# A change to a kernel

A Trainium2 kernel in Tile. Each change is traced through the code before it is run; then its result is given, and at the end why.

## The inputs

From the reference program:

~~~python
kernel_name = 'mk_seq_preln_d2_jaxref_r4_0e266a'
~~~

The reference program's inputs, by name, type and shape:

~~~text
L0_attn_x: float32 [1, 4096, 256]
L0_attn_Wk: float32 [64, 256]
L0_attn_Wv: float32 [64, 256]
L0_attn_Wq: float32 [64, 256]
L0_attn_fast_alpha: float32 []
L0_attn_slow_alpha: float32 []
L0_attn_nm_w1: float32 [128, 64]
L0_attn_nm_b1: float32 [128]
L0_attn_nm_w2: float32 [64, 128]
L0_attn_nm_b2: float32 [64]
L0_attn_ir_w1: float32 [64, 256]
L0_attn_ir_b1: float32 [64]
L0_attn_ir_w2: float32 [1, 64]
L0_attn_ir_b2: float32 [1]
L0_attn_pw: float32 [3, 256]
L0_attn_Wo: float32 [256, 64]
L0_attn_norm_w: float32 [64]
L0_ffn_w_router: float32 [256, 8]
L0_ffn_w1: float32 [8, 256, 1024]
L0_ffn_b1: float32 [8, 1024]
L0_ffn_w2: float32 [8, 1024, 256]
L0_ffn_b2: float32 [8, 256]
L1_attn_time_decay: float32 [256]
L1_attn_time_first: float32 [256]
L1_attn_W_tm: float32 [256, 768]
L1_attn_g1: float32 [256]
L1_attn_b1: float32 [256]
L1_attn_tmk: float32 [1, 1, 256]
L1_attn_tmv: float32 [1, 1, 256]
L1_attn_tmr: float32 [1, 1, 256]
L1_attn_W_cm: float32 [256, 1024]
L1_attn_W_cp: float32 [1024, 256]
L1_attn_g2: float32 [256]
L1_attn_b2: float32 [256]
L1_attn_cmk: float32 [1, 1, 256]
L1_attn_cmr: float32 [1, 1, 256]
L1_ffn_w1_w: float32 [1024, 256]
L1_ffn_w1_s: float32 [1024]
L1_ffn_w2_w: float32 [1024, 256]
L1_ffn_w2_s: float32 [1024]
L1_ffn_h1_w: float32 [1024, 1024]
L1_ffn_h1_s: float32 [1024]
L1_ffn_h2_w: float32 [1024, 1024]
L1_ffn_h2_s: float32 [1024]
L1_ffn_w3_w: float32 [256, 1024]
L1_ffn_w3_s: float32 [256]
~~~

## The kernel

This version passes the check below. Parts that the changes do not touch are left out, as marked.

~~~python
from contextlib import ExitStack
import concourse.bass as bass
import concourse.tile as tile
from concourse import mybir
from concourse.masks import make_identity
from concourse._compat import with_exitstack
F32 = mybir.dt.float32
I32 = mybir.dt.int32
F32R = mybir.dt.float32r
AF = mybir.ActivationFunctionType
ALU = mybir.AluOpType
AX = mybir.AxisListType
P = 128
S = 4096
D = 256
# ... lines 16 to 30 left out
for _name, _w in [
    ("alpha", 2), ("ir_b1", 1), ("ir_b2", 1), ("nm_b1", 1), ("nm_b2", 1), ("norm_w", 1),
    ("b1e", NE * FF // P), ("wd", 2), ("wu", 2), ("g1", 2), ("b1", 2), ("g2", 2), ("b2", 2),
    ("tm", 6), ("cmk", 2), ("cmr", 2), ("s1", 8), ("s2", 8), ("sh1", 8), ("sh2", 8), ("s3", D),
# ... lines 35 to 39 left out
def mk_seq_kernel(ctx: ExitStack, tc: tile.TileContext, a: dict, out: bass.AP):
# ... lines 41 to 69 left out
        o, _ = _COLS[name]
        return vec[:rows, o + i : o + i + 1]
    def cols(name):
        o, w = _COLS[name]
        return vec[:, o : o + w]
# ... lines 75 to 95 left out
    o, _ = _COLS["ir_b1"]
# ... lines 97 to 112 left out
    def bcast(ap, shape):
        return ap.to_broadcast(shape)
    class Plan:
        def __init__(self, steps=()):
            self.steps = list(steps)
        def at(self, time, rank, step):
            self.steps.append((time, rank, len(self.steps), step))
        def run(self):
            for _, _, _, step in sorted(self.steps, key=lambda s: s[:3]):
                step()
    MIX, OUT, FEED, REST = range(4)
# ... lines 124 to 150 left out
    NF = FF // P
    a1 = ctx_a.enter_context(tc.tile_pool(name="a1", bufs=1))
    a2 = ctx_a.enter_context(tc.tile_pool(name="a2", bufs=2))
    al = cols("alpha")
# ... lines 155 to 164 left out
    with tc.tile_pool(name="pow", bufs=1) as tmp:
# ... lines 166 to 195 left out
    before = ac.tile([P, NE, NE], F32, name="before")
# ... lines 197 to 221 left out
    for r in range(2 * NE * S // (8 * P)):
        d, r = (xe_d, ys_d)[r * 8 * P // (NE * S)], r % (NE * S // (8 * P))
        nc.sync.dma_start(
            out=d[r * 8 * P : (r + 1) * 8 * P, :].rearrange("(p r) d -> p r d", r=8),
            in_=bcast(zero.unsqueeze(1), [P, 8, D]),
# ... lines 227 to 258 left out
        base=0, channel_multiplier=-1,
# ... lines 260 to 270 left out
    memory = {"ns": None, "n": 0}
# ... lines 272 to 277 left out
    def root(out, x, scale, eps):
        nc.vector.tensor_scalar(out, x, scale, eps, ALU.mult, ALU.add)
# ... lines 280 to 292 left out
    def project(b):
# ... lines 294 to 359 left out
        def gates():
# ... lines 361 to 364 left out
            nc.vector.tensor_tensor(kd, us, bcast(ndec.unsqueeze(1), [P, NT, 2]), ALU.mult)
# ... lines 366 to 375 left out
        def keys():
            kq = z["KQ"] = KQ[b % 2]
            nc.vector.tensor_tensor(
                kq[:, :, 0, :], y["kq"][:, :, 0, :], bcast(y["rn"][:, :, 0:1], [P, NT, DS]),
                ALU.mult,
            )
        def queries():
            nc.vector.tensor_tensor(
                z["KQ"][:, :, 2:, :], bcast(y["kq"][:, :, 1:2, :], [P, NT, 2, DS]),
                bcast(y["rn"][:, :, 1:2].unsqueeze(3), [P, NT, 2, DS]), ALU.mult,
            )
        def ends():
            z["ke"] = a2.tile([P, NT, 2, DS], F32, tag="ke", name=f"ke_{b}", bufs=3)
            nc.vector.tensor_tensor(
                z["ke"], bcast(z["KQ"][:, :, 0:1, :], [P, NT, 2, DS]),
                bcast(kend.unsqueeze(1).unsqueeze(3), [P, NT, 2, DS]), ALU.mult,
            )
        def starts():
            ly = z["LY"] = a2.tile([P, NT, 2, 2, P], F32, tag="LY0", name=f"LY0_{b}")
            nc.vector.tensor_tensor(
                ly[:, :, :, 1, :DS], bcast(z["KQ"][:, :, 0:1, :], [P, NT, 2, DS]),
                bcast(y["kd"].unsqueeze(3), [P, NT, 2, DS]), ALU.mult,
            )
        def values():
            nc.vector.tensor_tensor(
                z["LY"][:, :, :, 1, DS:], bcast(z["v"].unsqueeze(2), [P, NT, 2, DS]),
                bcast(z["us"].unsqueeze(3), [P, NT, 2, DS]), ALU.mult,
            )
        def logits():
# ... lines 405 to 408 left out
            nc.vector.tensor_tensor(z["pr"], lg, bcast(mx.unsqueeze(2), [P, NT, 3]), ALU.subtract)
        def exps():
            nc.scalar.activation(z["pr"], z["pr"], AF.Exp)
        def shares():
# ... lines 413 to 416 left out
            nc.vector.tensor_tensor(pr, pr, bcast(sm.unsqueeze(2), [P, NT, 3]), ALU.mult)
            z["cr"] = a2.tile([P, NT, 2], F32, tag="cr", name=f"cr_{b}", bufs=4)
            nc.vector.tensor_tensor(
                z["cr"], pr[:, :, 0:2], bcast(al.unsqueeze(1), [P, NT, 2]), ALU.mult
            )
        def overlaps():
# ... lines 423 to 427 left out
            nc.vector.tensor_tensor(
                cw, z["pr"][:, :, 0:2], bcast(oma.unsqueeze(1), [P, NT, 2]), ALU.mult
            )
            nc.vector.tensor_tensor(cw, cw, bcast(qd.unsqueeze(2), [P, NT, 2]), ALU.mult)
        for t, rank, fn in (
# ... lines 433 to 446 left out
        ):
            plan.at(4 * PACE * b + t, rank, fn)
    def factors(b, i):
# ... lines 450 to 471 left out
        def lower():
# ... lines 473 to 478 left out
            nc.vector.tensor_tensor(y["G"], bcast(y["pg"][:, 1:2, :], [P, 2, P]), cmask, ALU.mult)
# ... lines 480 to 559 left out
        for t, rank, fn in (
            (-13, MIX, flip), (-12.75, OUT, keep), (-12.5, OUT, decayed), (-9, MIX, gram),
            (-8.75, OUT, lower), (-6, MIX, lambda: turn(0)), (-5.75, OUT, lambda: keep_turn(0)),
            (26, MIX, flip_d), (26.25, OUT, keep_d), (31, MIX, write), (31.25, OUT, keep_write),
            (33, MIX, carry), (33.25, OUT, keep_carry), (34, MIX, read),
        ):
            plan.at(PACE * (NT * b + i) + t, rank, fn)
        for j in range(7):
            t = PACE * (NT * b + i) + 4 * j
            for f in range(2):
                plan.at(t + f / 2, FEED, lambda j=j, f=f: factor(j, f))
            plan.at(t + 1, OUT, lambda j=j: keep_factor(j))
            if j < 5:
                plan.at(t + 2.5, MIX, lambda j=j: turn(j + 1))
                plan.at(t + 2.75, OUT, lambda j=j: keep_turn(j + 1))
    def finish(b):
# ... lines 576 to 583 left out
        def scaled():
            y["o2"] = a1.tile([P, NT, 2, DS], F32, tag="o2", name=f"o2_{b}")
            nc.vector.tensor_tensor(
                y["o2"], z["pP"], bcast(z["cr"].unsqueeze(3), [P, NT, 2, DS]), ALU.mult
# ... lines 588 to 594 left out
        def spread():
            y["ub"] = a1.tile([P, NT, DS], F32, tag="ub", name=f"ub_{b}")
            nc.scalar.copy(y["ub"], bcast(y["er"].unsqueeze(2), [P, NT, DS]))
# ... lines 598 to 601 left out
        def updates():
            y["d0"] = a1.tile([DS, TB], F32, tag="d0", name=f"d0_{b}")
            nc.scalar.activation(y["d0"], y["pu"], AF.Identity, scale=-0.1, bias=one[:DS])
            y["d1"] = a1.tile([DS, TB], F32, tag="d1", name=f"d1_{b}")
            nc.vector.scalar_tensor_tensor(y["d1"], y["pu"], 0.1, z["nuT"], ALU.mult, ALU.mult)
        def neural():
            ns = z["ns"] = a2.tile([DS, TB], F32, tag="ns", name=f"ns_{b}")
            last = memory["ns"]
            nc.vector.tensor_tensor_scan(
                ns, y["d0"], y["d1"], 0.0 if last is None else last[:, TB - 1 : TB],
# ... lines 612 to 614 left out
        def reads():
            w2 = a1.tile([P, NT, 2, DS], F32, tag="w2", name=f"w2_{b}")
            nc.vector.tensor_tensor(
                w2, z["W"], bcast(z["cw"].unsqueeze(3), [P, NT, 2, DS]), ALU.mult
# ... lines 619 to 630 left out
        def add_neural():
            on = y["on"] = a1.tile([P, NT, DS], F32, tag="on", name=f"on_{b}")
            nc.vector.tensor_tensor(
                on, y["pn"], bcast(z["pr"][:, :, 2:3], [P, NT, DS]), ALU.mult
# ... lines 635 to 642 left out
        def norm_o():
            nc.vector.tensor_tensor(
                y["o"], y["o"], bcast(y["rm"].unsqueeze(2), [P, NT, DS]), ALU.mult
            )
        def flip_o():
            y["po"] = psb([DS, TB], f"po_{b}")
            for i in range(NT):
                nc.tensor.transpose(y["po"][:, i * P : (i + 1) * P], y["o"][:, i, :], ident)
        def keep_o():
            y["oT"] = a1.tile([DS, TB], F32, tag="oT", name=f"oT_{b}")
            nc.scalar.activation(
                y["oT"], y["po"], AF.Identity, scale=col("norm_w", rows=DS)
# ... lines 655 to 666 left out
        for t, rank, fn in (
# ... lines 668 to 674 left out
        ):
            plan.at(4 * PACE * b + t, rank, fn)
    def route(b):
# ... lines 678 to 707 left out
        def below():
# ... lines 709 to 711 left out
            nc.vector.tensor_tensor(
                y["pr"], y["pl"], bcast(mx.unsqueeze(2), [P, NT, NE]), ALU.subtract
# ... lines 714 to 716 left out
        def probs():
# ... lines 718 to 721 left out
            nc.vector.tensor_tensor(pr, pr, bcast(sm.unsqueeze(2), [P, NT, NE]), ALU.mult)
            y["pj"], y["pi"] = bcast(pr.unsqueeze(2), sh), bcast(pr.unsqueeze(3), sh)
        def equal():
            y["eq"] = a1.tile(sh, F32, tag="eq", name=f"eq_{b}")
            nc.vector.tensor_tensor(y["eq"], y["pj"], y["pi"], ALU.is_equal)
            nc.vector.tensor_tensor(y["eq"], y["eq"], bcast(before.unsqueeze(1), sh), ALU.mult)
# ... lines 728 to 745 left out
        def places():
# ... lines 747 to 752 left out
            nc.vector.tensor_tensor(
                sp, sel[:, :, bs, :], bcast(pos.unsqueeze(1), [P, 2, NT, NE]), ALU.mult
# ... lines 755 to 773 left out
            after = a2.tile([P, 2 * NT], F32, tag="after", name=f"after_{b}")
# ... lines 775 to 782 left out
        def entries():
            sn = [P, NSLOT, 2 * NT]
            y["en"] = a1.tile(sn, F32, tag="en", name=f"en_{b}")
            nc.vector.tensor_tensor(
                y["en"], bcast(y["nr"].unsqueeze(1), sn), bcast(sid.unsqueeze(2), sn), ALU.is_equal
            )
            nc.vector.tensor_tensor(
                y["en"], y["en"],
                bcast(y["sf"].rearrange("p q i -> p (q i)").unsqueeze(1), sn), ALU.mult,
# ... lines 792 to 806 left out
        def gates():
            sg = a2.tile([P, 2, NT, NE], F32, tag="sp", name=f"sg_{b}")
            nc.vector.tensor_tensor(
                sg, sel[:, :, bs, :], bcast(y["pr"].unsqueeze(1), [P, 2, NT, NE]), ALU.mult
            )
            nc.vector.tensor_reduce(gate[:, :, bs], sg, AX.X, ALU.add)
        for t, rank, fn in (
# ... lines 814 to 822 left out
        ):
            plan.at(4 * PACE * b + (ROUTE if b < NB - 1 else LAST) + t, rank, fn)
    def full_slots():
        y = {}
        def pick():
            sh, n = [P, NFULL, NE * NFULL], NE * NFULL
            full = a1.tile([P, NE, NFULL], F32, tag="full", name="full")
            nc.vector.tensor_tensor(full, bcast(run.unsqueeze(2), [P, NE, NFULL]), offs, ALU.subtract)
            nc.vector.tensor_scalar(full, full, float(SL), None, ALU.is_ge)
            full = full.rearrange("p e j -> p (e j)")
            rank = a1.tile([P, n], F32, tag="frank", name="frank")
            nc.vector.tensor_tensor_scan(rank, ones[:, :n], full, 0.0, ALU.mult, ALU.add)
            nc.vector.tensor_tensor(rank, rank, full, ALU.mult)
            at = a1.tile(sh, F32, tag="fat", name="fat")
            nc.vector.tensor_tensor(
                at, bcast(rank.unsqueeze(1), sh), bcast(sid[:, 1 : NFULL + 1].unsqueeze(2), sh),
                ALU.is_equal,
            )
            nc.vector.tensor_tensor(
                at, at, bcast(offs.rearrange("p e j -> p (e j)").unsqueeze(1), sh), ALU.mult
# ... lines 843 to 847 left out
            nc.vector.tensor_tensor(
                ge, bcast(y["off"][0:1].unsqueeze(2), [1, NFULL, NE]),
                bcast(ebase[0:1].unsqueeze(1), [1, NFULL, NE]), ALU.is_ge,
# ... lines 851 to 878 left out
        for t, rank, fn in (
            (25.2, REST, pick), (25.3, MIX, turn), (26, REST, marks), (26.5, MIX, before_),
            (27, REST, without),
        ):
            plan.at(4 * PACE * FULL + ROUTE + t, rank, fn)
    def gelu(out, x, bias):
        nc.scalar.activation(out, x, AF.Gelu_apprx_tanh, bias=bias)
    def full_slot(k, ups, downs):
        z = {}
        def tokens():
            z["e"] = nc.values_load(expk[0:1, k : k + 1], engines=[on.SP], min_val=0, max_val=NE - 1)
            z["row"] = nc.values_load(
                offk[0:1, k : k + 1], engines=[on.SP], min_val=0, max_val=NE * S - SL
            )
            if k < 2:
                if k == 0:
                    early["xg"] = a1.tile([P, NT, D], F32, tag="xn", name="xg_f")
                z["xg"] = early["xg"][:, NS2 * k : NS2 * (k + 1), :]
            else:
                z["xg"] = a1.tile([P, NS2, D], F32, tag=("vh", "hn")[k - 2], name=f"xg_f{k}")
            nc.sync.dma_start(
                out=z["xg"], in_=xe_d[bass.ds(z["row"], SL), :].rearrange("(i p) d -> p i d", p=P)
            )
# ... lines 902 to 951 left out
        def store():
# ... lines 953 to 955 left out
        plan.at(FULL_AT, REST, tokens)
# ... lines 957 to 960 left out
        plan.at(ups[0] - 1.5, OUT, keep)
        du, dd = (ups[1] - ups[0]) / NF, (downs[1] - downs[0]) / NF
        for h in range(NF):
            plan.at(ups[0] + du * h, FEED, lambda h=h: up(h))
            plan.at(ups[0] + du * (h + 1), OUT, lambda h=h: keep_up(h))
        for i in range(NS2):
            for q in range(NF // 2):
                plan.at(downs[0] + dd * (4 * i + q), FEED, lambda i=i, q=q: down(i, q))
            plan.at(downs[0] + dd * (4 * i + 4), OUT, lambda i=i: add(i))
        plan.at(downs[1] + 0.1, REST, store)
        return fetch, fetch2
    def table_end():
# ... lines 973 to 976 left out
        po = psb([1, NREST], "po_t")
        nc.tensor.matmul(po, ones[:, 0:1], slots[:, :NREST], start=True, stop=True)
        off = a1.tile([1, NREST], F32, tag="toff", name="off")
        nc.vector.tensor_copy(off, po)
# ... lines 981 to 983 left out
        nc.vector.tensor_tensor(
            ge, bcast(off.unsqueeze(2), sn), bcast(ebase[0:1].unsqueeze(1), sn), ALU.is_ge
# ... lines 986 to 993 left out
    NREST = NSLOT - NFULL
# ... lines 995 to 997 left out
    at = (
        ((END - 25, END - 17), (END - 17, END - 5)), ((END - 5, END + 3), (END + 3, END + 12.5)),
        ((END + 13, END + 21), (END + 21, END + 29)), ((END + 29, END + 37), (END + 37, END + 45)),
    )
# ... lines 1002 to 1029 left out
    def ff_check(plan, time, q):
# ... lines 1031 to 1044 left out
        for k, step in ((0, load), (9.5, differences)):
            plan.at(time + k, REST, step)
# ... lines 1047 to 1064 left out
    def experts(slots, last):
        plan = Plan()
        s0 = slots[0]
        def slot(s):
# ... lines 1069 to 1128 left out
            def store():
# ... lines 1130 to 1136 left out
            plan.at(base - NF + 1, OUT, keep)
            for h in range(NF):
                plan.at(base + h, FEED, lambda h=h: up(h))
                plan.at(base + h + 1, OUT, lambda h=h: keep_up(h))
            base += SLOT + (NF if s < last else 0)
            for i in range(NS2):
                for k in range(NF // 2):
                    plan.at(base + 4 * i + k, FEED, lambda i=i, k=k: down(i, k))
                plan.at(base + 4 * i + 4, OUT, lambda i=i: add(i))
            plan.at(base + NF, REST, store)
# ... lines 1147 to 1168 left out
    TC = 256
    NC = S // TC
    NI = TC // P
    mhalf = moe_c.tile([P, 2, NI], F32, name="mhalf")
# ... lines 1173 to 1176 left out
    def half_tanh(x):
        nc.scalar.activation(x, x, AF.Tanh, scale=0.5)
    def tokens(d, n):
        return d[n * TC : (n + 1) * TC, :].rearrange("(i p) d -> p i d", p=P)
# ... lines 1181 to 1192 left out
    def mixing(own, plan):
# ... lines 1194 to 1196 left out
        at = plan.at
        omt = cc.tile([P, 6], F32, name="omt")
        nc.vector.tensor_scalar(omt, cols("tm"), -1.0, 1.0, ALU.mult, ALU.add)
        omk = cc.tile([P, 2], F32, name="omk")
        nc.vector.tensor_scalar(omk, cols("cmk"), -1.0, 1.0, ALU.mult, ALU.add)
        omr = cc.tile([P, 2], F32, name="omr")
        nc.vector.tensor_scalar(omr, cols("cmr"), -1.0, 1.0, ALU.mult, ALU.add)
# ... lines 1204 to 1216 left out
        def normed(srcs, mv, rs, nm):
            y = c2.tile([P, NI, D], F32, tag="tok", name=nm)
# ... lines 1219 to 1223 left out
        def flipped(src, nm):
            pt = psb([P, 2, TC], nm)
            for c in range(2):
                for i in range(NI):
# ... lines 1228 to 1231 left out
        def fetch(n):
            z = zs[n]
            def load():
                if n == 0:
                    z["x"] = cc.tile([P, NI, D], F32, name="xt_0")
                else:
                    z["x"] = c2.tile([P, NI, D], F32, tag="x", name=f"xt_{n}", bufs=5)
                nc.sync.dma_start(out=z["x"], in_=tokens(x1_d, n))
            def gather(q, i):
                if q == 0 and i == 0:
                    z["yg"] = c1.tile([P, 2, NI, D], F32, tag="yg", name=f"yg_{n}")
                t = n * NI + i
# ... lines 1244 to 1249 left out
            for q in range(2):
                for i in range(NI):
                    at(base + WHEN["gathers"][2 * q + i], REST, lambda q=q, i=i: gather(q, i))
        def time_mix(n):
            z = zs[n]
            base = TURN * n
            def combine():
                x = z["xs"] = [z["x"][:, i, :] for i in range(NI)]
                for q in range(2):
                    for i in range(NI):
                        t = n * NI + i
# ... lines 1261 to 1266 left out
            def roots():
                rs = z["rs"] = c2.tile([P, 2, NI], F32, tag="rs_t", name=f"rs_t_{n}")
# ... lines 1269 to 1288 left out
            def keep_i():
                xiT = z["xiT"] = c2.tile([P, 2, TC], F32, tag="fT", name=f"xiT_{n}")
                for c in range(2):
                    nc.scalar.activation(
                        xiT[:, c, :], z["pi"][:, c, :], AF.Identity, scale=col("g1", c),
                        bias=col("b1", c),
                    )
            def share(j):
                z["xm", j] = c2.tile([P, 2, TC], F32, tag="xm", name=f"xm_{n}_{j}", bufs=1)
                for h in range(2):
                    nc.scalar.activation(
                        z["xm", j][:, h, :], z["xaT"][:, h, :TC], AF.Identity,
                        scale=omt[:, 2 * j + h : 2 * j + h + 1],
# ... lines 1302 to 1318 left out
            for rank, step in (
                (REST, combine), (REST, moments), (REST, roots), (REST, norm_a), (MIX, flip_a),
                (REST, keep_a), (REST, norm_i), (MIX, flip_i), (REST, keep_i),
            ):
                at(base + WHEN[step.__name__], rank, step)
# ... lines 1324 to 1327 left out
        def wkv(n):
# ... lines 1329 to 1339 left out
            def maxima():
                m = with_last("wm", "m")
                for h in range(2):
                    nc.vector.tensor_tensor_scan(
                        m[:, h, 1:], bcast(col("wd", h), [P, TC]), z["kvr", 0][:, h, :],
# ... lines 1345 to 1389 left out
            def weights():
                nc.scalar.activation(z["e1"], z["e1"], AF.Exp)
                nc.scalar.activation(z["d"], z["d"], AF.Exp, scale=-1.0)
# ... lines 1393 to 1431 left out
            for rank, step in (
# ... lines 1433 to 1435 left out
            ):
                at(base + WHEN[step.__name__], rank, step)
            for q in range(4):
                at(base + WHEN["invert"][q], REST, lambda q=q: invert(q))
        def channel_mix(n, turn):
            z = zs[n]
            base = TURN * turn
            def flip_back():
                if n == 0:
                    nc.scalar.copy(z["x2T"][:, :, 0:1], zs[NC - 1]["x2T"][:, :, TC : TC + 1])
                z["px"] = psc([P, NI, D], f"px2_{n}")
                for i in range(NI):
# ... lines 1448 to 1452 left out
            def moments():
                z["mv"] = stats([z["px"][:, i, :] for i in range(NI)], f"ln4_{n}", "c")
            def roots():
                z["rs"] = c2.tile([P, NI], F32, tag="rs_c", name=f"rs_c_{n}")
                root_of(z["rs"], z["mv"][:, :, 1])
            def norm():
                z["xn"] = normed(
                    [z["px"][:, i, :] for i in range(NI)], z["mv"], z["rs"], f"xc_{n}"
# ... lines 1461 to 1463 left out
            def keep():
                xnT = z["xnT"] = c2.tile([P, 2, TC], F32, tag="fT", name=f"xcT_{n}")
                for c in range(2):
                    nc.scalar.activation(
                        xnT[:, c, :], z["pc"][:, c, :], AF.Identity, scale=col("g2", c),
                        bias=col("b2", c),
                    )
            def shares():
                z["xk"] = c1.tile([P, 2, TC], F32, tag="xk", name=f"xk_{n}")
                z["rr"] = c1.tile([P, 2, TC], F32, tag="rr", name=f"rr_{n}")
                for t, w in ((z["rr"], omr), (z["xk"], omk)):
                    for c in range(2):
                        nc.scalar.activation(
                            t[:, c, :], z["x2T"][:, c, :TC], AF.Identity, scale=w[:, c : c + 1]
# ... lines 1478 to 1488 left out
            def mix(g, h):
                nc.vector.scalar_tensor_tensor(
                    z["k2"][:, g, h], z["pk", g, h], col("cmk", h),
                    bcast(z["xk"][:, h : h + 1, :], [P, 2, TC]), ALU.mult, ALU.add,
# ... lines 1493 to 1522 left out
            def flip_out():
                z["py"] = psb([P, NI, D], f"py_{n}")
                for i in range(NI):
# ... lines 1526 to 1532 left out
            for rank, name, step in (
                (MIX, "flip_back", flip_back), (REST, "moments_c", moments), (REST, "roots_c", roots),
                (REST, "norm_c", norm), (MIX, "flip_c", flip), (REST, "keep_c", keep),
                (REST, "shares", shares), (REST, "share_r", share_r), (OUT, "gate_r", gate_r),
                (REST, "gated_c", gated), (REST, "total_c", total), (MIX, "flip_out", flip_out),
                (REST, "result_c", result),
            ):
                at(base + WHEN[name], rank, step)
            for (g, h), t in zip(((0, 0), (0, 1), (1, 0), (1, 1)), WHEN["up"]):
                at(base + t, MIX, lambda g=g, h=h: up(g, h))
                for q, step in ((1, mix), (2, relu), (2, square)):
                    at(base + t + q, REST, lambda step=step, g=g, h=h: step(g, h))
# ... lines 1545 to 1554 left out
    def ff_split(own, plan):
        d2 = own.enter_context(tc.tile_pool(name="d2", bufs=2))
        at = plan.at
        TP = 2 * TC
        banks = [0]
        def psf(shape, name):
            banks[0] += 1
            if banks[0] % 4:
                return psa(shape, name)
            return ps.tile(shape, F32, tag="p", name=name, bufs=1)
        def halves(tag, shape, nm, bufs=None):
            return [
                d2.tile(shape, F32R, tag=f"{tag}{u}", name=f"{nm}_{u}", bufs=bufs) for u in ("hi", "lo")
            ]
        def product(pp, w, x, k, kk):
            for u in range(2):
                nc.tensor.matmul(
                    pp, w, x[u][:, k, :], start=(k == 0 and u == 0), stop=(k == kk - 1 and u == 1)
                )
        def pair(p, two, base):
            z = {"part": {}}
            def moments(g):
                n, x, _ = two[g]
                st = d2.tile([P, NI, 6], F32, tag="st", name=f"ln5_st_{n}", bufs=1)
                mv = z["mv"] = d2.tile([P, NI, 2], F32, tag="mv", name=f"ln5_mv_{n}", bufs=1)
                for i in range(NI):
                    nc.vector.bn_stats(out=st[:, i, :], in_=x()[:, i, :])
                    nc.vector.bn_aggr(out=mv[:, i, :], in_=st[:, i, :])
            def roots(g):
                z["rs"] = d2.tile([P, NI], F32, tag="rs", name=f"ln5_rs_{two[g][0]}", bufs=1)
                root_of(z["rs"], z["mv"][:, :, 1])
            def norm(g):
                n, x, _ = two[g]
                z["xn"] = d2.tile([P, NI, D], F32, tag="xn", name=f"xf_{n}", bufs=1)
                for i in range(NI):
                    nc.vector.tensor_scalar(
                        z["xn"][:, i, :], x()[:, i, :], z["mv"][:, i, 0:1], z["rs"][:, i : i + 1],
                        ALU.subtract, ALU.mult,
                    )
            def flip(g):
                z["pt"] = psf([P, 2, TC], f"xfT_{two[g][0]}")
                for c in range(2):
                    for i in range(NI):
                        nc.tensor.transpose(
                            z["pt"][:, c, i * P : (i + 1) * P],
                            z["xn"][:, i, c * P : (c + 1) * P], ident,
                        )
            def keep(g):
                if g == 0:
                    z["x"] = halves("x", [P, 2, TP], f"xf_p{p}", 1)
                hi, lo = (x[:, :, g * TC : (g + 1) * TC] for x in z["x"])
                nc.scalar.copy(hi, z["pt"])
                nc.vector.tensor_tensor(lo, z["pt"], hi.bitcast(F32), ALU.subtract)
            def fetch(q):
                w = d2.tile([P, FF], F32R, tag="part", name=f"part_{p}_{q}", bufs=4)
                if q < 4:
                    v = w.rearrange("p (i c n) -> p i c n", i=2, c=2)
                    cut = slice(2 * q * P, 2 * (q + 1) * P)
                    srcs = [(v[:, i], a[nm][:, cut]) for i, nm in enumerate(("w1T", "w2T"))]
                else:
                    if q < 4 + 2 * NF:
                        nm, j = ("h1T", "h2T")[(q - 4) // NF], (q - 4) % NF
                        src = a[nm][:, j * P : (j + 1) * P]
                    else:
                        j = q - 4 - 2 * NF
                        src = a["w3T"][j * FF // 2 : (j + 1) * FF // 2, :]
                    v = w.rearrange("p (c n) -> p c n", n=src.shape[1])
                    srcs = [(v, src)]
                z["part"][q] = v
                for o, src in srcs:
                    nc.gpsimd.dma_start(out=o, in_=src.rearrange("(c p) n -> p c n", p=P))
            def first(j):
                for i in range(2):
                    z["h0", j, i] = psf([P, TP], f"pf{i}_{p}_{j}")
                    for c in range(2):
                        product(
                            z["h0", j, i], z["part"][j // 2][:, i, c, (j % 2) * P : (j % 2 + 1) * P],
                            z["x"], c, 2,
                        )
            def layer(l, src, j, half):
                nm = ("sh1", "sh2")[l]
                if half == 0:
# ... lines 1637 to 1649 stand in the diff
            def act(nm, j):
                if j == 0:
                    z[nm] = halves("h", [P, NF, TP], f"{nm}_{p}")
                h = z[nm, "h", j] = d2.tile([P, TP], F32, tag="hf", name=f"hf_{nm}_{p}_{j}", bufs=3)
                if nm == "h0":
                    sl = d2.tile([P, TP], F32, tag="sl", name=f"sl_{p}_{j}")
                    nc.scalar.activation(sl, z["h0", j, 0], AF.Silu, scale=col("s1", j))
                    nc.vector.scalar_tensor_tensor(
                        h, z["h0", j, 1], col("s2", j), sl, ALU.mult, ALU.mult
                    )
                else:
                    nc.scalar.activation(h, z[nm, j], AF.Gelu, scale=col(nm, j))
            def split(nm, j):
                h = z[nm, "h", j]
                hi, lo = z[nm]
                nc.scalar.copy(hi[:, j, :], h)
                nc.vector.tensor_tensor(lo[:, j, :], h, hi[:, j, :].bitcast(F32), ALU.subtract)
            def again(g):
# ... lines 1668 to 1688 stand in the diff
                at(base + 7 + j, OUT, lambda j=j: act("h0", j))
                at(base + 7 + j + (1.2 if j < NF - 1 else 0.1), OUT, lambda j=j: split("h0", j))
            for l, src in ((0, "h0"), (1, "sh1")):
                t = base + 14 + 2 * NF * l
                for j in range(NF):
                    for half in range(2):
                        at(
                            t + 2 * j + half, FEED,
                            lambda l=l, src=src, j=j, half=half: layer(l, src, j, half),
# ... lines 1698 to 1705 stand in the diff
    def ff_whole(own):
        d1 = own.enter_context(tc.tile_pool(name="d1", bufs=1))
        d2 = own.enter_context(tc.tile_pool(name="d2", bufs=2))
        def part(nm, k, j, n, q):
            t = d2.tile([P, k, n], F32, tag="w", name=f"{nm}_{q}_{j}", bufs=3)
            nc.sync.dma_start(
                out=t, in_=a[nm][:, j * n : (j + 1) * n].rearrange("(c p) n -> p c n", p=P)
            )
            return t
        w3s = load_rows(d1, "w3s", a["w3T"])
        for b in range(NB):
            xb = d1.tile([P, NT, D], F32, tag="x", name=f"xb_{b}")
            nc.sync.dma_start(
                out=xb, in_=x2_d[b * TB : (b + 1) * TB, :].rearrange("(i p) d -> p i d", p=P)
            )
            xn = d1.tile([P, NT, D], F32, tag="xn", name=f"xg_{b}")
            layernorm(d2, [xb[:, i, :] for i in range(NT)], xn, f"ln6_{b}")
            xnT = d1.tile([P, 2, TB], F32, tag="xnT", name=f"xgT_{b}")
            to_features(xn, NT, lambda c, pt: nc.vector.tensor_copy(xnT[:, c, :], pt), f"xgT_{b}")
            cur = d2.tile([P, NF, TB], F32, tag="h", name=f"g0_{b}")
            for j in range(NF):
                p1 = psa([P, TB], f"pg1_{b}_{j}")
                p2 = psb([P, TB], f"pg2_{b}_{j}")
                for pp, nm in ((p1, "w1T"), (p2, "w2T")):
                    w = part(nm, 2, j, P, b)
                    for c in range(2):
                        nc.tensor.matmul(pp, w[:, c, :], xnT[:, c, :], start=(c == 0), stop=(c == 1))
                sl = d2.tile([P, TB], F32, tag="sl", name=f"gl_{b}_{j}")
                nc.scalar.activation(sl, p1, AF.Silu, scale=col("s1", j))
                nc.vector.scalar_tensor_tensor(cur[:, j, :], p2, col("s2", j), sl, ALU.mult, ALU.mult)
            for nm, src in (("sh1", "h1T"), ("sh2", "h2T")):
                nxt = d2.tile([P, NF, TB], F32, tag="h", name=f"g{nm}_{b}")
                for j in range(NF):
                    w = part(src, NF, j, P, b)
                    pp = psa([P, TB], f"pg{nm}_{b}_{j}")
                    for k in range(NF):
                        nc.tensor.matmul(
                            pp, w[:, k, :], cur[:, k, :], start=(k == 0), stop=(k == NF - 1)
                        )
                    nc.scalar.activation(nxt[:, j, :], pp, AF.Gelu, scale=col(nm, j))
                cur = nxt
            ot = d1.tile([P, NT, D], F32, tag="ot", name=f"og_{b}")
            for i in range(NT):
                pp = psb([P, D], f"pg3_{b}_{i}")
                for k in range(NF):
                    nc.tensor.matmul(
                        pp, cur[:, k, i * P : (i + 1) * P], w3s[:, k, :],
                        start=(k == 0), stop=(k == NF - 1),
                    )
                nc.vector.tensor_tensor(ot[:, i, :], pp, cols("s3"), ALU.mult)
                nc.gpsimd.tensor_tensor(ot[:, i, :], ot[:, i, :], xb[:, i, :], ALU.add)
            nc.sync.dma_start(
                out=out[b * TB : (b + 1) * TB, :].rearrange("(i p) d -> p i d", p=P), in_=ot
            )
    front = Plan()
    chunks = mixing(ctx_r, front)
    front.steps.sort(key=lambda s: s[:3])
    later = [s for s in front.steps if s[0] >= CUT]
    both = first_slots()
    for t, rank, _, step in front.steps[: len(front.steps) - len(later)]:
        both.at(among(t), rank, step)
    with tc.manual_schedule():
        both.run()
    n_slots = nc.values_load(counti, min_val=0, max_val=NREST)
    pass
    moe_stack.close()
    with ExitStack() as own:
        plan = Plan(later)
        pair = ff_split(own, plan)
        chunks = chunks[1:] + chunks[:1]
        for n, x, time in chunks:
            plan.at(time, REST, lambda n=n, x=x: nc.sync.dma_start(out=tokens(x2_d, n), in_=x()))
        for p in range(NC // 2):
            two = chunks[2 * p : 2 * p + 2]
            pair(p, two, two[1][2])
        with tc.manual_schedule():
            plan.run()
    ctx_r.close()
    inexact = nc.values_load(flagi, min_val=0, max_val=1)
    with tc.If(inexact > 0):
        with ExitStack() as own:
            ff_whole(own)
def kernel(**inputs):
# ... lines 1789 to 1801 left out
    parts = {
# ... lines 1803 to 1821 left out
        "sh2": chunks(g[M1 + "h2_s"]),
        "s3": spread(g[M1 + "w3_s"]),
# ... lines 1824 to 1863 left out
~~~

## The check

Each version is built for the chip and then run in the instruction-level simulator with its race detector on. The run must end, and the outputs must be finite and agree with the reference within bounds. A version can fail by a data race, a semaphore race, a deadlock, NaN or inf, wrong values, a read of memory that it has not written, or a refusal by the build. The simulator fills memory that was never written with NaN and refuses most reads of bytes that still belong to an earlier tile. Tile gives a tile its slot at its first write; tiles of one tag take their slots in the order in which the code first writes them, while other ready work may be reordered; a deadlock over slots is found when the kernel is built.

## Change 1, to the kernel above

~~~diff
--- before.py
+++ after.py
@@ -1637,13 +1637,17 @@
                     z[nm, j] = psf([P, TP], f"p{nm}_{p}_{j}")
                 for k in range(half * NF // 2, (half + 1) * NF // 2):
                     product(z[nm, j], z["part"][4 + NF * l + j][:, k, :], z[src], k, NF)
-            def last(i):
-                if i % 2 == 0:
-                    z["po"] = psf([P, NI, D], f"pf3_{p}_{i}")
-                for k in range(NF):
+            def last(i, ks):
+                if ks[0] == 0:
+                    if i < 3:
+                        bank = psf([P, D] if i < 2 else [P, NI, D], f"pf3_{p}_{i}")
+                        z["po", i] = bank if i < 2 else bank[:, 0, :]
+                    if i == 2:
+                        z["po", 3], z["two"] = bank[:, 1, :], bank
+                for k in ks:
                     for u in range(2):
                         nc.tensor.matmul(
-                            z["po"][:, i % 2, :], z["sh2"][u][:, k, i * P : (i + 1) * P],
+                            z["po", i], z["sh2"][u][:, k, i * P : (i + 1) * P],
                             z["part"][4 + 2 * NF + k // 4][:, k % 4, :],
                             start=(k == 0 and u == 0), stop=(k == NF - 1 and u == 1),
                         )
@@ -1668,21 +1672,25 @@
                 n = two[g][0]
                 z["xo", g] = d2.tile([P, NI, D], F32, tag="xo", name=f"xo_{n}")
                 nc.sync.dma_start(out=z["xo", g], in_=tokens(x2_d, n))
-            def scale(g):
-                z["ot"] = d2.tile([P, NI, D], F32, tag="ot", name=f"ot_{two[g][0]}")
-                nc.vector.tensor_tensor(
-                    z["ot"], z["po"], bcast(cols("s3").unsqueeze(1), [P, NI, D]), ALU.mult
-                )
+            def scale(i):
+                if i % NI == 0:
+                    z["ot", i // NI] = d2.tile([P, NI, D], F32, tag="ot", name=f"ot_{two[i // NI][0]}")
+                if i < 2:
+                    nc.vector.tensor_tensor(z["ot", 0][:, i, :], z["po", i], cols("s3"), ALU.mult)
+                else:
+                    nc.vector.tensor_tensor(
+                        z["ot", 1], z["two"], bcast(cols("s3").unsqueeze(1), [P, NI, D]), ALU.mult
+                    )
             def store(g):
-                nc.vector.tensor_tensor(z["ot"], z["ot"], z["xo", g], ALU.add)
-                nc.sync.dma_start(out=tokens(out, two[g][0]), in_=z["ot"])
+                nc.vector.tensor_tensor(z["ot", g], z["ot", g], z["xo", g], ALU.add)
+                nc.sync.dma_start(out=tokens(out, two[g][0]), in_=z["ot", g])
             for g in range(2):
                 for t, rank, step in (
                     (1, REST, moments), (1, REST, roots), (2, REST, norm), (4.5, MIX, flip),
                     (4.5, REST, keep),
                 ):
                     at(two[g][2] + t, rank, lambda step=step, g=g: step(g))
-                for t, rank, step in ((44, REST, again), (48, OUT, scale), (49, REST, store)):
+                for t, rank, step in ((44, REST, again), (49, REST, store)):
                     at(base + t + 2 * g, rank, lambda step=step, g=g: step(g))
             for j in range(NF):
                 at(base + 6 + j, FEED, lambda j=j: first(j))
@@ -1698,8 +1706,14 @@
                         )
                     at(t + 2 * j + 2, OUT, lambda l=l, j=j: act(("sh1", "sh2")[l], j))
                     at(t + 2 * j + (2.1 if j < NF - 1 else 2), OUT, lambda l=l, j=j: split(("sh1", "sh2")[l], j))
-            for i in range(2 * NI):
-                at(base + 46 + i, FEED, lambda i=i: last(i))
+            at(base + 46, FEED, lambda: last(0, range(NF - 2)))
+            at(base + 46.5, FEED, lambda: last(1, range(NF - 2)))
+            at(base + 47, FEED, lambda: last(0, range(NF - 2, NF)))
+            at(base + 47, FEED, lambda: last(1, range(NF - 2, NF)))
+            for i in range(2, 2 * NI):
+                at(base + 46 + i, FEED, lambda i=i: last(i, range(NF)))
+            for i in range(3):
+                at(base + (50 if i == 2 else 48), OUT, lambda i=i: scale(i))
             for q in range(4 + 2 * NF + 2):
                 at(base + 2 * q + (1.6 if q == 2 else 0.3), MIX, lambda q=q: fetch(q))
         return pair
~~~

### Trace

1. Hunks in order.
   - `last(i)` becomes `last(i, ks)`. It now makes three `psf` tiles per pair (`[P, D]`, `[P, D]`, `[P, NI, D]`) instead of two, stored under `z["po", i]` and `z["two"]`.
   - `scale(g)` becomes `scale(i)`. It writes `z["ot", 0]` in two halves and `z["ot", 1]` whole, under tag `ot` with 2 slots.
   - `store(g)` reads `z["ot", g]`.
   - The schedule tuple drops `(48, OUT, scale)`.
   - The `last` loop is replaced by four split calls at 46, 46.5, 47, 47, then `last(2)` and `last(3)` at 48 and 49, with `scale` at 48, 48, 50.

2. Constants. `("s1", 8)` with `col("s1", j)` over NF gives NF = 8, so FF = 1024. `TC = 256` and `NI = TC // P` = 2, with D = 256. `range(NF - 2)` is k = 0..5 and `range(NF - 2, NF)` is k = 6, 7.

3. Names in `last`.
   - `last(0, 0..5)`: `ks[0]` is 0 and i < 3, so `bank = psf([P, D])` and `z["po", 0]` is the tile.
   - `last(1, 0..5)` does the same for `z["po", 1]`.
   - `last(0, 6..7)` has `ks[0]` = 6, so it makes no tile and writes the existing one.
   - `last(2, 0..7)` makes `[P, 2, 256]`; `z["po", 2]` is `bank[:, 0, :]`, and `z["po", 3], z["two"] = bank[:, 1, :], bank`.
   - `last(3, 0..7)` passes `ks[0] == 0`, but neither inner `if` is true, so the unbound `bank` is never touched. Its key was set one unit earlier.

   No key is missing.

4. Accumulation. Are two groups open at once in one bank? Between 46 and 47 groups 0 and 1 are both open. The Trainium skill's PSUM page says that a second `first_mm` clears the first group's bits over the whole 2 KiB bank. The tiles for i = 0 and i = 1 are separate, and PSUM tiles are padded to one bank, so the two `start=True` matmuls clear different banks. Group 0 runs k = 0..5 with start at k = 0, then k = 6, 7 with stop at k = 7, u = 1: 16 matmuls. Group 1 is the same.

   Groups 2 and 3 share a bank. Group 2 finishes all 16 matmuls at 48 before group 3 starts at 49. The start of group 3 clears bits and leaves data, so columns 0..255 keep their sums. Closed.

5. Operands of the matmul. The output is `[128, 256]` fp32, 1 KiB, within a bank. The stationary operand is `z["sh2"][u][:, k, i*P:(i+1)*P]`, 128 columns, with i up to 3 covering TP = 512. The moving operand is `z["part"][20 + k // 4][:, k % 4, :]`, 256 wide. For q = 20 and 21, `src` has FF/2 = 512 rows of width 256, viewed as c = 4, so `k % 4` fits. Both operands keep their dtype from before.

6. Are the inputs written before the reads in program order? For l = 1, t = base + 30. With j = 6 the split is at 44.1. With j = 7 the act and split are both at 46, OUT, act inserted first. OUT is rank 1 and FEED rank 2, so `last(0, 0..5)` at 46 FEED comes after all of them. If float rounding moved the j = 7 split slightly past base + 46, the early call no longer needs k = 7; its reader is at 47. `fetch(20)` is at 40.3 and `fetch(21)` at 42.3. Closed.

7. `part` slots, 4 buffers. The last readers of q = 20 and q = 21 are `last(3)` at base + 49, the same time as in the old loop. The next pair's `fetch(2)` at base' + 5.6 takes the slot of q = 20, and `fetch(3)` at base' + 6.3 that of q = 21. No last use moved later, so no new slot cycle arises there. The `h` halves also keep their last read at 49.

8. PSUM slots, the main suspicion. Calls to `psf` per pair were 2 flips + 16 in `first` + 16 in `layer` + 2 = 36, a multiple of 4. Now they are 37, so the `banks[0] % 4` phase drifts by one each pair, and any position can meet the one-slot tag `"p"`. Can a tile of `"p"` be needed while the previous `"p"` tile still has a later reader?

   A second `"p"` comes exactly four `psf` calls later, so the question is whether any tile survives four further calls.
   - A layer tile is allocated at t + 2j and read at t + 2j + 2 OUT, ahead of the next allocation in FEED: no further layer call in between.
   - A `first` pair lives one unit, with the act at base + 7 + j OUT before the next FEED: one further call for the first of the two.
   - A flip is read by `keep` at the same time.
   - `last(0)` lives from 46 to 48, with `last(1)` inside.
   - `last(1)` lives from 46.5 to 48.
   - The bank of `last(2)` and `last(3)` lives from 48 to 50.

9. Correction for pair overlap: the next pair's calls must be counted too. If `fetch(2)` at base' + 5.6 is planned after `last(3)` at base + 49, whose slot it waits for, base' is above about base + 43.4; that is taken here as a passing order. The next `first(0)` at base' + 6 then lies beyond 49.4, and `first(1)` beyond 50.4, after `scale(2)`. The next pair's flips add at most two calls.
   - Window 46..48 for `last(0)`: `last(1)` and at most a flip or so. The flip for g = 1 at base' + 4.5 is past 47.9.
   - Window 48..50: at most a flip and the two tiles of `first(0)`, three calls.

   Four further calls do not fit, so `"p"` closes. The old code already had the 48..50 window of the same length.

10. The other three calls in four go to `psa`, whose definition and slot count are left out. In the new window one extra tile is live, at most two from `last` plus a brief flip. `first` already holds two live at once with its two tiles per step, so the peak of this code's own tiles is not raised. Whether a mixing tile shares that tag cannot be settled on the printed lines.

11. `scale`. At 48 OUT, `scale(0)` creates `ot` 0 and writes `[:, 0, :]` from `z["po", 0]`; `scale(1)` writes `[:, 1, :]`. Each takes one PSUM input `[P, 256]` and `cols("s3")`, `[P, 256]` in SBUF; only one PSUM tensor input is allowed, and that holds. Both follow the group tails at 47. At 50, `scale(2)` reads the whole `[P, 2, 256]` bank after `last(3)` at 49. The loop `range(3)` does not call `scale(3)`, and nothing needs it. While VectorE reads banks 0 and 1, `last(2)` writes a third tile. If that tile takes a released slot, Tile adds the wait.

12. `store(0)` at 49 follows both halves at 48, and `store(1)` at 51 follows 50. `again` at 44 and 46 writes `xo` first. `ot` is allocated twice per pair in order 0, 1 with 2 slots, as before. The slot of pair p's `ot` 0 is reused at base' + 48, long after the store. The lambdas bind `i=i`; the bare ones use only constants and the `last` of their own `pair` call. Output rows come from `two[g][0]`, and i = 2g, 2g + 1 map to g through `i // NI`. Values are unchanged.

13. Weighing. No wrong index, missing key or shared accumulation bank was found. The riskiest new access is the interleaved accumulation of groups 0 and 1, closed by the separate `bank = psf([P, D] if i < 2 else ...)`. The residual risk is a slot deadlock through the drifting rotation and the unseen `psa`. The forecast is a pass.

Verdict before the run: it passes the check (chance of passing: 85 in 100).

### Result

The version passed the check.

## Why change 1 passed

A near version read memory that it had not written, or went out of bounds:

~~~text
RuntimeError: Attempt to read data for sbuf tensor ot_2_11332 (id: 1758) accessed memory that's potentially conflicting with
  - y_f2_6131 (line 950, id: 1134)
  - hT_f3_6173 (line 938, id: 1144)
~~~

From that version to this one:

~~~diff
--- before.py
+++ after.py
@@ -1639,9 +1639,10 @@
                     product(z[nm, j], z["part"][4 + NF * l + j][:, k, :], z[src], k, NF)
             def last(i, ks):
-                if ks[0] == 0 and i < 3:
-                    z["po", i] = psf([P, D] if i < 2 else [P, NI, D], f"pf3_{p}_{i}")
-                if i == 2 and ks[0] == 0:
-                    z["po", 3] = z["po", 2][:, 1, :]
-                    z["po", 2] = z["po", 2][:, 0, :]
+                if ks[0] == 0:
+                    if i < 3:
+                        bank = psf([P, D] if i < 2 else [P, NI, D], f"pf3_{p}_{i}")
+                        z["po", i] = bank if i < 2 else bank[:, 0, :]
+                    if i == 2:
+                        z["po", 3], z["two"] = bank[:, 1, :], bank
                 for k in ks:
                     for u in range(2):
@@ -1673,13 +1674,15 @@
                 nc.sync.dma_start(out=z["xo", g], in_=tokens(x2_d, n))
             def scale(i):
-                g, i = i // NI, i % NI
-                if i == 0:
-                    z["ot"] = d2.tile([P, NI, D], F32, tag="ot", name=f"ot_{two[g][0]}")
-                nc.vector.tensor_tensor(
-                    z["ot"][:, i, :], z["po", NI * g + i], cols("s3"), ALU.mult
-                )
+                if i % NI == 0:
+                    z["ot", i // NI] = d2.tile([P, NI, D], F32, tag="ot", name=f"ot_{two[i // NI][0]}")
+                if i < 2:
+                    nc.vector.tensor_tensor(z["ot", 0][:, i, :], z["po", i], cols("s3"), ALU.mult)
+                else:
+                    nc.vector.tensor_tensor(
+                        z["ot", 1], z["two"], bcast(cols("s3").unsqueeze(1), [P, NI, D]), ALU.mult
+                    )
             def store(g):
-                nc.vector.tensor_tensor(z["ot"], z["ot"], z["xo", g], ALU.add)
-                nc.sync.dma_start(out=tokens(out, two[g][0]), in_=z["ot"])
+                nc.vector.tensor_tensor(z["ot", g], z["ot", g], z["xo", g], ALU.add)
+                nc.sync.dma_start(out=tokens(out, two[g][0]), in_=z["ot", g])
             for g in range(2):
                 for t, rank, step in (
@@ -1710,6 +1713,6 @@
             for i in range(2, 2 * NI):
                 at(base + 46 + i, FEED, lambda i=i: last(i, range(NF)))
-            for i in range(2 * NI):
-                at(base + (48 if i < 2 else 47 + i), OUT, lambda i=i: scale(i))
+            for i in range(3):
+                at(base + (50 if i == 2 else 48), OUT, lambda i=i: scale(i))
             for q in range(4 + 2 * NF + 2):
                 at(base + 2 * q + (1.6 if q == 2 else 0.3), MIX, lambda q=q: fetch(q))
~~~

The easiest place to break is the interleaving of `scale` and `store`: the plan sorts by time, then rank, so an OUT step at 49 runs before a REST step at 49.

In the near version `scale(2)` is set at `47 + i` = 49, OUT. It rebinds the single name `z["ot"]` to the second chunk's tile and writes only `[:, 0, :]`. Then `store(0)` at 49, REST, adds `xo` of chunk 0 to that tile and reads both halves. The half `[:, 1, :]` is written only at 50, so those bytes still belong to earlier tiles. The message names the tile, `ot_2_11332`, and the old owners `y_f2_6131` and `hT_f3_6173`, but not the reading instruction. That it is the add in `store(0)` is likely.

Here `z["ot", i // NI]` and `z["ot", g]` give each chunk its own name, and `scale(2)` at 50 writes the whole of `z["ot", 1]` after `store(0)` at 49. Either alone appears enough; neither alone was run. The kernel before the change also used one `z["ot"]`; there the second `scale` came at 50, after `store(0)` at 49.

The deciding rule, for most reads a tile's bytes must be written before they are read, comes from the message and the description of the check; the order comes from the code.

On a chip. No chip run of this version is shown, and a pass in the simulator leaves that open.

The trace in hindsight. The forecast was right. Step 12 decided it: `store(0)` at 49 after both halves at 48, `store(1)` at 51 after 50. It did not say that the per-chunk key matters or that an OUT step at 49 would precede `store(0)`. Recounted: 36 and 37 `psf` calls, 44.1, 46, 5.6, 43.4 and 16 matmuls all agree. 

Step 9 took its bound on base' from "a passing order", and "at most a flip" for 48..50 was a guess, since the chunk times are left out: two flips plus the two tiles of `first(0)` would be four calls. Step 10 left `psa` open. The pass settles both slot doubts for this build, because a slot deadlock is found while building.

To carry over. When a planned step is split and retimed, sort the steps by time and rank and check, for every name in a shared dict, which tile it holds when each reader runs and whether all of that tile has been written.
